# A change to a kernel

A Trainium2 kernel in raw Bass. Each change is traced through the code before it is run; then its result is given, and at the end why.

## The kernel

This version passes the check below. Parts that the changes do not touch are left out, as marked.

~~~python
from contextlib import ExitStack
import concourse.bass as bass
from concourse import mybir
F32 = mybir.dt.float32
F32R = mybir.dt.float32r
I32 = mybir.dt.int32
U32 = mybir.dt.uint32
ALU = mybir.AluOpType
ACT = mybir.ActivationFunctionType
P = 128
B, S, D = 4, 256, 256
T = B * S
NT = T // P
KD = D // P
HK, HV = 16, 32
REP = HV // HK
E, F = 8, 512
ES = 1024 // F
EA = E + ES
FJ = F // P
KS = 4
NBLK = 2 + 2 * REP
BH = B * REP
NM = BH * 2
C32, C64 = 32, 64
EC = 384
EPS_L2 = 1e-6
EPS_RMS = 1e-6
EPS_LN = 1e-5
LOG1P = 15
def at_least(eng, sem, per_group, group, count):
    value = group * per_group + count
    if isinstance(value, int) and value <= 0:
        return
    eng.wait_ge(sem, value)
def apart(eng, passed):
    eng.sem_inc(passed, 1)
def build(nc, x, w_heads, w_out, w_b, w_a, dt_bias, A_log, norm_w, router_w, w_up, w_down, out):
    n_dram = nc.dram_tensor("n_scratch", (4, REP * B * 3, C32, C32), F32).ap()
    r_dram = nc.dram_tensor("r_scratch", (4, 2 * REP * B, C32, C32), F32).ap()
    eg_dram = nc.dram_tensor("eg_scratch", (HK, REP * B * EC), F32).ap()
    with ExitStack() as ctx:
        def sb(name, shape, dt=F32, where=ctx):
            return where.enter_context(nc.sbuf_tensor(name, shape, dt))
        def sem(name, where=ctx):
            return where.enter_context(nc.semaphore(name))
        passed = sem("waits_passed")
        acc = sb("acc", [P, NT, D])
        xhi = sb("xhi", [P, KD, T], F32R)
        xlo = sb("xlo", [P, KD, T], F32R)
        start = sb("start", [P, EC])
        ident = start[:, 0:P]
        ones = sb("ones", [P, 1])
        beta = sb("beta", [P, HK, NT, REP])
        coef = sb("coef", [P, EA, NT])
        nwneg = sb("nwneg", [P, 1])
        wraw = sb("wraw", [P, KD * NBLK * P + (2 + REP) * KS])
        whi = [sb("whi0", [P, KD, NBLK * P], F32R)]
        wlo = [sb("wlo0", [P, KD, NBLK * P], F32R)]
        taps = [sb("taps0", [P, 2 + REP, KS])]
        head_w_in = sem("head_weights_in")
        head_w_hi = sem("head_hi_made")
        head_w_lo = sem("head_lo_made")
        with ExitStack() as c2:
            w1 = [sb(f"w1_{i}", [P, KD, 2 * F], F32, c2) for i in range(2)]
# ... lines 66 to 88 left out
            top = sb("top", [P, NT, 8], F32, c2)
# ... lines 90 to 101 left out
            pG = [c2.enter_context(nc.psum_tensor(f"pG{i}", [P, 512], F32)) for i in range(2)]
            pU = [c2.enter_context(nc.psum_tensor(f"pU{i}", [P, 512], F32)) for i in range(2)]
            pD = [c2.enter_context(nc.psum_tensor(f"pD{i}", [P, 2, D], F32)) for i in range(4)]
# ... lines 105 to 128 left out
            NH = 2 * FJ
            DVE_XN, ACT_STD = 2 * NT + 4, 1
            ACT_XT, ACT_XHI = ACT_STD + 4, ACT_STD + 8
            N_LO = DVE_XN + 4
            N_LG = N_LO + 3
            N_TOP = N_LG + 2 * NT + 2
            N_Y = N_TOP + 2 + 1
            N_ABS = N_Y + 1
            N_SP = N_ABS + 4 + 4 + (LOG1P - 3) // 2 + 4
            def hslot(j, par):
                return j if j else (0 if par == 0 else FJ)
            with nc.Block() as block:
# ... lines 141 to 143 left out
                    def load(e, par):
                        if not isinstance(e, int):
                            at_least(sp, w_hi, 2, e, -2)
                            apart(sp, passed)
                            at_least(sp, w_lo, 2, e, -2)
                            apart(sp, passed)
                        at_least(sp, w_in, 32, e, 0)
                        sp.dma_start(w1[par][:], w_up[bass.ds(e, 1)].rearrange("o p k f -> p (o k) f")).then_inc(w_in, 16)
                        sp.dma_start(w2[par][:], w_down[bass.ds(e, 1)].rearrange("o p k f -> p (o k) f")).then_inc(w_in, 16)
# ... lines 153 to 171 left out
                def _(gp):
                    gp.memset(start[:], 0.0).then_inc(pool, 1)
                    gp.memset(ones[:], 1.0).then_inc(pool, 1)
                    gp.memset(coef[:, E:EA, :], 1.0).then_inc(pool, 1)
                    gp.iota(iota_i[:], pattern=[[1, E]], base=0, channel_multiplier=0).then_inc(pool, 1)
# ... lines 177 to 180 left out
                    def split(e, par):
                        gp.wait_ge(w_in, e * 32 + 32)
                        at_least(gp, w_hi, 2, e, 2)
                        at_least(gp, down_full, 4, e, -4)
                        gp.tensor_tensor(w1lo[par][:], w1[par][:], w1hi[par][:].bitcast(F32), ALU.subtract).then_inc(w_lo, 1)
                        gp.tensor_tensor(w2lo[par][:], w2[par][:], w2hi[par][:].bitcast(F32), ALU.subtract).then_inc(w_lo, 1)
# ... lines 187 to 198 left out
                    def hi(e, par):
                        a.wait_ge(w_in, e * 32 + 32)
                        at_least(a, down_full, 4, e, -4)
                        a.copy(w1hi[par][:], w1[par][:]).then_inc(w_hi, 1)
                        a.copy(w2hi[par][:], w2[par][:]).then_inc(w_hi, 1)
                    def hidden(e, par, n):
                        j, half = n // 2, n % 2
                        a.wait_ge(gate_full, e * NH + n + 1)
                        at_least(a, hidden_made, NH, e, n - 1)
                        a.activation(sg[n % 2][:], pG[n % 2][:], ACT.Silu).then_inc(silu_made, 1)
                    def parts(e, par, n):
                        j, half = n // 2, n % 2
                        a.wait_ge(hidden_made, e * NH + n + 1)
                        at_least(a, down_full, 4, e, 0 if j else -4)
                        a.copy(hhi[:, hslot(j, par), half * 512:(half + 1) * 512], h32[n % 2][:]).then_inc(hhi_made, 1)
# ... lines 214 to 230 left out
                    def expert(e, par, more):
                        for n in range(NH):
                            hidden(e, par, n)
                            if n:
                                parts(e, par, n - 1)
                            if n == 1 and more:
                                hi(e + 1, 1 - par)
                            if isinstance(e, int) and e < 2:
                                setup(e, n)
                        parts(e, par, NH - 1)
# ... lines 241 to 259 left out
                def _(v):
                    def hidden(e, par, n):
                        v.wait_ge(up_full, e * NH + n + 1)
                        v.wait_ge(silu_made, e * NH + n + 1)
                        at_least(v, hhi_made, NH, e, n - 1)
                        at_least(v, hlo_made, NH, e, n - 1)
                        v.tensor_tensor(h32[n % 2][:], pU[n % 2][:], sg[n % 2][:], ALU.mult).then_inc(hidden_made, 1)
                    def parts(e, par, n):
                        j, half = n // 2, n % 2
                        v.wait_ge(hhi_made, e * NH + n + 1)
                        place = (slice(None), hslot(j, par), slice(half * 512, (half + 1) * 512))
                        v.tensor_tensor(hlo[place], h32[n % 2][:], hhi[place].bitcast(F32), ALU.subtract).then_inc(hlo_made, 1)
                    def add(e, par, n):
                        if n == 0:
                            if isinstance(e, int) and e == 0:
# ... lines 275 to 279 left out
                        for i in range(2):
                            t = 2 * n + i
                            at_least(v, down_added, NT, e, t + 1 - NT)
                            v.scalar_tensor_tensor(out=acc[:, t, :], in0=pD[n][:, i, :], scalar=cf[par][:, t:t + 1],
                                                   in1=acc[:, t, :], op0=ALU.mult, op1=ALU.add).then_inc(down_added, 1)
                    done = [N_LO]
                    def step(ins):
                        done[0] += 1
                        ins.then_inc(dve, 1)
                        v.wait_ge(dve, done[0])
                    def setup(e, n):
                        if (e, n) == (0, 0):
                            v.tensor_scalar(nwneg[:], nw[:], -1.0, None, ALU.mult).then_inc(dve, 1)
                            v.tensor_copy(iota_f[:], iota_i[:]).then_inc(dve, 1)
                            done[0] += 2
# ... lines 295 to 358 left out
                    v.wait_ge(dve, 2 * NT)
                    v.tensor_scalar(rstd[:], mv[:, :, 1], EPS_LN, None, ALU.add).then_inc(dve, 1)
                    v.wait_ge(act, ACT_STD)
                    v.reciprocal(rstd[:], rstd[:]).then_inc(dve, 1)
# ... lines 363 to 386 left out
                def _(te):
# ... lines 388 to 437 left out
                    def expert(e, par, before):
                        up(e, par, 0)
                        up(e, par, 1)
                        if before:
                            for n in range(4):
                                down(e - 1, 1 - par, n)
                        for n in range(2, NH):
                            up(e, par, n)
                    expert(0, 0, False)
                    expert(1, 1, True)
                    with te.Fori(1, EA // 2) as m:
                        expert(m * 2, 0, True)
                        expert(m * 2 + 1, 1, True)
                    for n in range(4):
                        down(EA - 1, 1, n)
        with ExitStack() as c3:
# ... lines 454 to 461 left out
            gated = sb("gated", [P, REP, T], F32, c3)
            sq = sb("sq", [P, BH, S], F32, c3)
            zs = [sb(f"zs{i}", [P, REP, T], F32, c3) for i in range(2)]
            vn = sb("vn", [P, NM, P], F32, c3)
            sk = sb("sk", [P, NT], F32, c3)
            sqe = [sb(f"sqe{i}", [P, NT], F32, c3) for i in range(2)]
            rk2 = sb("rk2", [P, NT], F32, c3)
            wneg = sb("wneg", [P, NT, REP], F32, c3)
            ssk = sb("ssk", [P, NT], F32, c3)
            nm = [sb(f"nm{i}", [P, BH, 2, EC], F32, c3) for i in range(2)]
            halves = [sb(f"halves{i}", [P, NM * C64], F32, c3) for i in range(2)]
            rb = halves[0][C64:P].rearrange("p (i c) -> p i c", c=C32)
            p2 = halves[0][0:C64].rearrange("p (m t) -> p m t", t=C64)
            prod = halves[1][C64:P, 0:256]
            t64 = halves[1][0:C64].rearrange("p (m t) -> p m t", t=C64)
            rf = sb("rf", [P, NM, P], F32, c3)
            an = sb("an", [P, NM, P], F32, c3)
            zz = an
            tc2 = sb("tc2", [P, NM, C32], F32, c3)
            p1 = sb("p1", [P, NM, C32], F32, c3)
            f2 = sb("f2", [P, NT, REP], F32, c3)
            fr = sb("fr", [P, NT, REP], F32, c3)
            pj = [c3.enter_context(nc.psum_tensor(f"pj{i}", [P, 2, S], F32)) for i in range(2)]
            pk1 = c3.enter_context(nc.psum_tensor("pk1", [P, 2, S], F32))
            pk2 = c3.enter_context(nc.psum_tensor("pk2", [P, 2, P], F32))
            ra = [c3.enter_context(nc.psum_tensor(f"ra{i}", [P, 512], F32)) for i in range(2)]
            rv = [c3.enter_context(nc.psum_tensor(f"rv{i}", [P, 512], F32)) for i in range(2)]
            wo_in = sem("w_out_in", c3)
            eg_in = sem("decays_in", c3)
            pj_full = sem("proj_full", c3)
            tap_made = sem("first_tap_made", c3)
            conv_step = sem("conv_step", c3)
            silu_made = sem("kqv_made", c3)
            z_made = sem("z_made", c3)
# ... lines 496 to 501 left out
            blocks_out_sem = sem("blocks_out", c3)
            r_out = sem("inverse_blocks_out", c3)
            rb_in = sem("blocks_in", c3)
            elim = sem("elimination_step", c3)
            back_in = sem("inverse_blocks_in", c3)
            tt_made = sem("block_transposes_made", c3)
            a_full = sem("ra_full", c3)
            a_free = sem("ra_emptied", c3)
            v_full = sem("rv_full", c3)
            v_free = sem("rv_emptied", c3)
            o_sq = sem("output_squared", c3)
            f_step = sem("norm_factor_step", c3)
            f_root = sem("norm_factor_root", c3)
            acc_step = sem("acc_first_head", c3)
            init = sem("heads_init", c3)
            out_sem = sem("out_written", c3)
            NELIM = 2 * (C32 - 2) + 1
            ORDER = ("K0 P4 P5 SA TR0 K1 SO P6 OUT0 OUT1 K2 TR1 TR2 TR3 P7 OUT2 P8 OUT3 P9 P10 OUT4 P11 LA1 K3 LA2 P0 P1 "
                     "LB1_0 LB1_1 LB2_0 LB2_1 OUT5 U1_0 OUT6 U1_1 OUT7 SQ N21_0 N21_1 U2_0 U2_1 P2 O0 VT0 O1 P3 VT1 O2 O3 "
                     "VT2 VT3").split()
            ORDER_A = ("P4 P5 TR0 S4 P6 W SO TR1 TR2 S5 P7 P8 TR3 P9 SQ S6 P10 LA1 P11 LA2 P0 LB1_0 LB1_1 S7 LB2_0 LB2_1 P1 "
                       "U1_0 SK U1_1 S0 U2_0 U2_1 P2 VT0 O0 S1 O1 P3 VT1 O2 O3 VT2 VT3 S2 S3").split()
            ORDER_V = ("K0 P4 K1 SO P5 P6 OUT0 OUT1 P7 OUT2 K2 LA1 K3 P0 OUT3 OUT4 OUT5 OUT6 OUT7 SQ N21_0 N21_1 P1 P2 O0 O1 "
                       "P3 O2 O3").split()
            RING_A = {"TR": 4, "LA1": 1, "LA2": 1, "LB1": 2, "LB2": 2, "U1": 2, "U2": 2, "VT": 4}
            RING_V = {"SQ": 1, "N21": 2, "O": 4, "SO": 1, "OUT": 8}
            def kind(item):
                return item.split("_")[0] if "_" in item else (item if item in ("LA1", "LA2", "SQ", "SK", "SO", "W") else item.rstrip("0123456789"))
            EARLY = {"W", "P0", "P1", "P2", "P3", "S0", "S1", "S2", "S3"}
            FRONT = {"P", "S", "SQ", "SK", "K", "VT"}
            TAIL = {"SA", "SO", "OUT"}
            VTAIL = RING_V["SO"] + RING_V["OUT"]
            AFIRST, VFIRST = RING_A["VT"], RING_V["SQ"]
            APER, VPER = sum(RING_A.values()), sum(RING_V.values())
            class Iteration:
                def __init__(self, b, odd, order, early=True, front=True, back=True, tail=True):
                    def present(order):
                        return [i for i in order if (early if i in EARLY else front if kind(i) in FRONT else
                                                    tail if kind(i) in TAIL else back)]
                    self.b, self.odd = b, odd
                    self.items = present(order)
                    def before(i):
                        if i < 0:
                            return 0, 0
                        v = VFIRST + VPER * i - (VTAIL if i else 0) - (RING_V["SQ"] if i == NG else 0)
                        return AFIRST + APER * i, v
                    counted = isinstance(b, int)
                    (aodd, vodd) = before(b if counted else odd + 2)
                    self.abase, self.vbase = (aodd, vodd) if counted else (AFIRST + APER * b, VFIRST + VPER * b - VTAIL)
                    ring_a = [i for i in present(ORDER) if kind(i) in RING_A]
                    ring_v = [i for i in present(ORDER) if kind(i) in RING_V]
                    self.apos = {i: n for n, i in enumerate(ring_a)}
                    self.vpos = {i: n for n, i in enumerate(ring_v)}
                    self.abank = {i: ra[(aodd + n) % 2] for n, i in enumerate(ring_a)}
                    self.vbank = {i: rv[(vodd + n) % 2] for n, i in enumerate(ring_v)}
                def a(self, item):
                    return self.abase + self.apos[item] + 1
                def v(self, item):
                    return self.vbase + self.vpos[item] + 1
                def a_before(self, item):
                    if isinstance(self.b, int) and self.b <= 0:
                        return AFIRST if self.b == 0 and kind(item) in FRONT else 0
                    return AFIRST + APER * (self.b - 1) + FULL_A[item] + 1
                def v_before(self, item):
                    if isinstance(self.b, int) and self.b <= 0:
                        return VFIRST if self.b == 0 and kind(item) in FRONT else 0
                    return VFIRST - VTAIL + VPER * (self.b - 1) + FULL_V[item] + 1
            FULL_A = {i: n for n, i in enumerate([i for i in ORDER if kind(i) in RING_A])}
            FULL_V = {i: n for n, i in enumerate([i for i in ORDER if kind(i) in RING_V])}
            NG = HK
            def iterations(eng, run, order):
                run(Iteration(-2, 0, [i for i in order if i != "W"], front=False, back=False, tail=False))
                run(Iteration(-1, 1, sorted(order, key=lambda i: kind(i) != "K"), back=False, tail=False))
                run(Iteration(0, 0, order, tail=False))
                with eng.Fori(0, (NG - 4) // 2) as m:
                    run(Iteration(m * 2 + 1, 1, order))
                    run(Iteration(m * 2 + 2, 0, order))
                run(Iteration(NG - 3, 1, order))
                run(Iteration(NG - 2, 0, order, early=False))
                run(Iteration(NG - 1, 1, order, early=False, front=False))
                run(Iteration(NG, 0, order, early=False, front=False, back=False))
            def number(item):
                return int(item.split("_")[1]) if "_" in item else int(item[len(kind(item)):])
            def piece(j):
                return (j % 2, j // 2) if j < 4 else (j // 2, j % 2)
            def group(it, j):
                return (it.b + 2, it.odd) if j < 4 else (it.b + 1, 1 - it.odd)
            def is_gate(j):
                return j >= 8
            def col(half_):
                return slice(half_ * 512, (half_ + 1) * 512)
            block = c3.enter_context(nc.Block())
            @block.sync
            def _(sp):
                def load_weights(n):
                    at_least(sp, head_w_hi, 1, n, 0)
                    apart(sp, passed)
                    at_least(sp, head_w_lo, 2, n, 0)
                    sp.dma_start(wraw[:], w_heads[bass.ds(n, 1)].rearrange("o p f -> p (o f)")).then_inc(head_w_in, 16)
                def load_decays(n):
                    at_least(sp, nm_made, 16, n, 0)
                    sp.dma_start(eg[:].rearrange("p r b s -> p (r b s)"),
                                 eg_dram[bass.ds(n, 1), :].rearrange("o n -> (o n)").partition_broadcast(P)).then_inc(eg_in, 16)
                def load_w_out(n, it):
                    sp.wait_ge(v_free, it.v("OUT7"))
                    apart(sp, passed)
                    sp.dma_start(wo[:], w_out[bass.ds(n, 1)].rearrange("o p r d -> p (o r) d")).then_inc(wo_in, 16)
# ... lines 609 to 637 left out
                def run(it):
# ... lines 639 to 649 left out
                    if "OUT7" in it.vpos and "O3" not in it.vpos:
                        out_v = out.rearrange("b (h p) d -> p (b h) d", p=P)
                        for t in range(0, NT, 4):
                            sp.wait_ge(v_free, it.v(f"OUT{t + 3}"))
                            sp.dma_start(out_v[:, t:t + 4, :], acc[:, t:t + 4, :]).then_inc(out_sem, 16)
                        sp.wait_ge(out_sem, 32)
                iterations(sp, run, ORDER_A + ORDER_V)
            @block.gpsimd
            def _(gp):
                def split_lo(n, par):
                    gp.wait_ge(head_w_in, 16 * n + 16)
                    at_least(gp, pj_full, 12, n, -12)
                    at_least(gp, conv_step, 24, n, -24)
                    at_least(gp, elim, NELIM, n, -NELIM)
                    apart(gp, passed)
                    gp.tensor_copy(taps[par][:], wraw[:, KD * NBLK * P:].rearrange("p (c k) -> p c k", k=KS)).then_inc(head_w_lo, 1)
                    gp.wait_ge(head_w_hi, n + 1)
                    gp.tensor_tensor(wlo[par][:], wraw[:, 0:KD * NBLK * P].rearrange("p (k f) -> p k f", k=KD),
                                     whi[par][:].bitcast(F32), ALU.subtract).then_inc(head_w_lo, 1)
                def eliminate(n, it):
# ... lines 670 to 675 left out
                    for t in range(C32 - 2, 0, -1):
# ... lines 677 to 679 left out
                        gp.tensor_tensor(tmp, rb[:, 0:t, t:t + 1].to_broadcast([4 * NM, t, w]),
                                         rb[:, t:t + 1, t + 1:].to_broadcast([4 * NM, t, w]), ALU.mult).then_inc(elim, 1)
                        gp.wait_ge(elim, n * NELIM + count + 1)
                        gp.tensor_tensor(rb[:, 0:t, t + 1:], rb[:, 0:t, t + 1:], tmp, ALU.add).then_inc(elim, 1)
                        count += 2
                gp.memset(rf[:], 0.0).then_inc(init, 1)
# ... lines 686 to 689 left out
                def run(it):
                    if "W" in it.items:
                        split_lo(it.b + 2, it.odd)
                    if "K3" in it.items:
                        eliminate(it.b + 1, it)
                iterations(gp, run, ["W", "K3"])
            @block.scalar
            def _(a):
                def split_hi(n, par):
                    a.wait_ge(head_w_in, 16 * n + 16)
                    at_least(a, pj_full, 12, n, -12)
                    a.copy(whi[par][:], wraw[:, 0:KD * NBLK * P].rearrange("p (k f) -> p k f", k=KD)).then_inc(head_w_hi, 1)
                def tap(n, par, j):
                    a.wait_ge(pj_full, 12 * n + j + 1)
                    if j == 0:
                        a.wait_ge(head_w_lo, 2 * n + 1)
                    at_least(a, silu_made, 8, n, j - 1)
                    a.activation(conv[j % 2][:], pj[j % 2][:], ACT.Copy,
                                 scale=taps[par][:, piece(j)[0], KS - 1:KS]).then_inc(tap_made, 1)
                def silu(n, it, q):
                    a.wait_ge(conv_step, 24 * n + 3 * (q + 1))
                    if q < 4:
                        blk, half = piece(q)
                        at_least(a, kk_full, B, n, 0)
                        at_least(a, sq_made, 1, n, 0)
                        a.activation(kq[:, 2 * half:2 * half + 2, blk, :], conv[q % 2][:], ACT.Silu).then_inc(silu_made, 1)
                    else:
                        at_least(a, a_full, 1, it.a_before("VT3"), 0)
                        a.activation(vT[:, q // 2 - 2, col(q % 2)], conv[q % 2][:].rearrange("p b s -> p (b s)"),
                                     ACT.Silu).then_inc(silu_made, 1)
                def gate(n, par, it, j):
                    at_least(a, v_free, 1, it.v_before("O3"), 0)
                    a.wait_ge(pj_full, 12 * n + j + 1)
                    a.activation(zs[par][:, (j - 8) // 2, col(j % 2)], pj[j % 2][:].rearrange("p b s -> p (b s)"),
                                 ACT.Silu).then_inc(z_made, 1)
                def run(it):
                    b, odd, items = it.b, it.odd, it.items
                    n, par = b + 1, 1 - odd
                    for item in items:
                        k = kind(item)
                        if item == "W":
                            split_hi(b + 2, odd)
                        elif k == "P":
                            j = number(item)
                            if is_gate(j):
                                gate(n, par, it, j)
                            else:
                                tap(*group(it, j), j)
                        elif k == "S":
                            silu(group(it, number(item))[0], it, number(item))
                        elif item == "SQ":
                            a.wait_ge(silu_made, 8 * n + 4)
                            if "SO" in it.vpos:
                                a.wait_ge(v_full, it.v("SO"))
                            a.activation(sq[:, 0:B, :], kq[:, :, 1, :], ACT.Square).then_inc(sq_made, 1)
                        elif item == "SK":
                            a.wait_ge(small, 16 * n + 14)
                            at_least(a, a_free, 1, it.a_before("VT3"), 0)
                            a.activation(ssk[:], sk[:], ACT.Sqrt).then_inc(sk_made, 1)
                        elif k == "TR":
                            i = number(item)
                            a.wait_ge(a_full, it.a(item))
                            a.copy(an[:, 4 * i:4 * i + 4, :].rearrange("p m t -> p (m t)"), it.abank[item][:]).then_inc(a_free, 1)
                        elif item == "LA1":
                            a.wait_ge(a_full, it.a(item))
                            bank = it.abank[item]
                            a.copy(p1[0:C32].rearrange("p m t -> p (m t)"), bank[0:C32, :])
                            a.copy(p1[C64:C64 + C32].rearrange("p m t -> p (m t)"), bank[C64:C64 + C32, :]).then_inc(a_free, 1)
                        elif item == "LA2":
                            a.wait_ge(a_full, it.a(item))
                            bank = it.abank[item][:].rearrange("p (m t) -> p m t", t=C32)
# ... lines 761 to 776 left out
                        elif k == "VT":
                            i = number(item)
                            a.wait_ge(a_full, it.a(item))
                            if i == 0:
                                a.wait_ge(sk_made, n + 1)
                            for r in range(REP):
                                for c in range(2):
                                    ins = a.activation(vn[:, c * BH + 2 * i + r, :], it.abank[item][:, (2 * r + c) * P:(2 * r + c + 1) * P],
                                                       ACT.Copy, scale=ssk[:, 2 * i + c:2 * i + c + 1])
                            ins.then_inc(a_free, 1)
                        elif k == "O":
                            i = number(item)
                            a.wait_ge(v_full, it.v(item))
                            a.activation(sq[:, 2 * i:2 * i + 2, :], it.vbank[item][:].rearrange("p (r s) -> p r s", r=2),
                                         ACT.Square).then_inc(o_sq, 1)
                        elif item == "SO":
                            a.wait_ge(v_free, it.v(item))
                            a.activation(fr[:], f2[:], ACT.Sqrt).then_inc(f_root, 1)
                iterations(a, run, ORDER_A)
            @block.vector
            def _(v):
                def convolve(n, par, j):
                    v.wait_ge(tap_made, 8 * n + j + 1)
                    for s in range(1, KS):
                        if s > 1:
                            v.wait_ge(conv_step, 24 * n + 3 * j + s - 1)
                        y = conv[j % 2][:, :, s:S]
                        v.scalar_tensor_tensor(out=y, in0=pj[j % 2][:, :, 0:S - s],
                                               scalar=taps[par][:, piece(j)[0], KS - 1 - s:KS - s], in1=y,
                                               op0=ALU.mult, op1=ALU.add).then_inc(conv_step, 1)
                def decays(n, par, b_):
                    count = 16 * n + 4 * b_
                    if b_ == 0:
                        v.wait_ge(eg_in, 16 * n + 16)
                    for r in range(REP):
                        decay = eg[:, r, b_, :]
                        v.tensor_tensor_scan(decay, decay, start[:], 0.0, ALU.mult, ALU.add).then_inc(decay_made, 1)
                    v.wait_ge(kk_full, B * n + b_ + 1)
                    for c, bank in ((0, pk1), (1, pk2)):
                        t = 2 * b_ + c
                        v.tensor_tensor_reduce(out=nm[par][:, REP * b_, 0, c * P:(c + 1) * P], in0=bank[:, 0, 0:P], in1=ident,
                                               scale=1.0, scalar=EPS_L2, op0=ALU.mult, op1=ALU.add,
                                               accum_out=sk[:, t:t + 1]).then_inc(small, 1)
                    two = slice(2 * b_, 2 * b_ + 2)
                    v.wait_ge(small, count + 2)
                    v.reciprocal(rk2[:, two], sk[:, two]).then_inc(small, 1)
                    v.wait_ge(small, count + 3)
                    v.scalar_tensor_tensor(out=wneg[:, two], in0=beta[:, bass.ds(n, 1), two, :].rearrange("p o t r -> p (o t) r"),
                                           scalar=-1.0, in1=rk2[:, two].unsqueeze(2).to_broadcast([P, 2, REP]),
                                           op0=ALU.mult, op1=ALU.mult).then_inc(small, 1)
                    v.wait_ge(small, count + 4)
                    for r in range(REP):
                        v.wait_ge(decay_made, 2 * B * n + 2 * b_ + r + 1)
                        bh = b_ * REP + r
                        for c, bank, lo, hi in ((0, pk1, 0, S), (1, pk2, S, EC)):
                            w = hi - lo
                            v.scalar_tensor_tensor(out=nm[par][:, bh, :, lo:hi], in0=bank[:], scalar=wneg[:, 2 * b_ + c, r:r + 1],
                                                   in1=eg[:, r, b_, lo:hi].unsqueeze(1).to_broadcast([P, 2, w]),
                                                   op0=ALU.mult, op1=ALU.mult).then_inc(nm_made, 1)
                def run(it):
                    b, odd, items = it.b, it.odd, it.items
                    n, par = b + 1, 1 - odd
                    if not isinstance(b, int) or b >= 0:
                        v.wait_ge(v_free, it.vbase)
                    for item in items:
                        k = kind(item)
                        if k == "P" and not is_gate(number(item)):
                            convolve(*group(it, number(item)), number(item))
                        elif item == "SQ":
                            v.wait_ge(v_full, it.v(item))
                            v.tensor_scalar(sqe[par][:], it.vbank[item][:, 0:NT], EPS_L2, EPS_RMS * P,
                                            ALU.add, ALU.mult).then_inc(v_free, 1)
                        elif k == "K":
                            decays(n, par, number(item))
                        elif item == "LA1":
                            v.wait_ge(back_in, 64 * b + 64)
                            v.transpose(t64[0:C32, :, 0:C32], rf[0:C32, :, 0:C32]).then_inc(tt_made, 1)
                            v.transpose(t64[C32:C64, :, C32:C64], rf[C32:C64, :, C32:C64]).then_inc(tt_made, 1)
                            v.transpose(tc2[C64:C64 + C32], rf[C64:C64 + C32, :, C64:C64 + C32]).then_inc(tt_made, 1)
                        elif k == "N21":
                            i = number(item)
                            v.wait_ge(v_full, it.v(item))
                            part = vn[:, BH + 4 * i:BH + 4 * i + 4, :]
                            v.tensor_tensor(part, it.vbank[item][:].rearrange("p (m t) -> p m t", t=P), part, ALU.add).then_inc(v_free, 1)
                        elif k == "O":
                            i = number(item)
                            if i == 0:
                                v.wait_ge(z_made, 4 * b + 4)
                                if "OUT7" in it.vpos:
                                    v.wait_ge(v_full, it.v("OUT7"))
                            v.wait_ge(o_sq, 4 * b + i + 1)
                            v.scalar_tensor_tensor(out=gated[:, :, i * S:(i + 1) * S],
                                                   in0=it.vbank[item][:].rearrange("p (r s) -> p r s", r=2),
                                                   scalar=nwneg[:, 0:1], in1=zs[odd][:, :, i * S:(i + 1) * S],
                                                   op0=ALU.mult, op1=ALU.mult).then_inc(v_free, 1)
                        elif item == "SO":
                            v.wait_ge(v_full, it.v(item))
                            v.scalar_tensor_tensor(out=f2[:], in0=it.vbank[item][:, 0:NT * REP].rearrange("p (t r) -> p t r", r=REP),
                                                   scalar=1.0 / P, in1=sqe[par][:].unsqueeze(2).to_broadcast([P, NT, REP]),
                                                   op0=ALU.mult, op1=ALU.add).then_inc(v_free, 1)
                        elif k == "OUT":
                            t = number(item)
                            if t == 0:
                                v.wait_ge(f_root, b)
                                v.reciprocal(fr[:], fr[:]).then_inc(f_step, 1)
                                v.wait_ge(f_step, b)
                            v.wait_ge(v_full, it.v(item))
                            bank = it.vbank[item]
                            v.scalar_tensor_tensor(out=acc[:, t, :], in0=bank[:, 0:D], scalar=fr[:, t, 0:1], in1=acc[:, t, :],
                                                   op0=ALU.mult, op1=ALU.add).then_inc(acc_step, 1)
                            v.wait_ge(acc_step, NT * (b - 1) + t + 1)
                            v.scalar_tensor_tensor(out=acc[:, t, :], in0=bank[:, D:2 * D], scalar=fr[:, t, 1:2], in1=acc[:, t, :],
                                                   op0=ALU.mult, op1=ALU.add).then_inc(v_free, 1)
                iterations(v, run, ORDER_V)
            @block.tensor
            def _(te):
                def project(n, par, j):
# ... lines 894 to 898 left out
                    elif is_gate(j - 2):
                        te.wait_ge(z_made, 4 * n + j - 9)
                    else:
                        te.wait_ge(conv_step, 24 * n + 3 * (j - 1))
                    blk, half = piece(j)
# ... lines 904 to 910 left out
                def fill_a(it, item, after=None):
                    place = it.apos[item] - 1 if after is None else max(it.apos[item] - 1, it.apos[after] + 1)
                    at_least(te, a_free, 1, it.abase, place)
                    return it.abank[item]
                def fill_v(it, item, after=None):
                    place = it.vpos[item] - 1 if after is None else max(it.vpos[item] - 1, it.vpos[after] + 1)
                    at_least(te, v_free, 1, it.vbase, place)
                    return it.vbank[item]
                def diagonal(par, m):
                    return nm[par][:, m % BH, 0, S * (m // BH):S * (m // BH) + P]
                def run(it):
                    b, odd, items = it.b, it.odd, it.items
                    n, par = b + 1, 1 - odd
                    for item in items:
                        k = kind(item)
                        if k == "P":
                            project(*group(it, number(item)), number(item))
                        elif item == "SQ":
                            bank = fill_v(it, item)
                            te.wait_ge(sq_made, n + 1)
                            for t in range(NT):
                                ins = te.matmul(bank[:, t:t + 1], sq[:, t // 2, t % 2 * P:t % 2 * P + P], ones[:],
                                                start=True, stop=True)
                            ins.then_inc(v_full, 1)
                        elif k == "K":
                            i = number(item)
                            at_least(te, nm_made, 16, n, 4 * i)
                            te.wait_ge(silu_made, 8 * n + 2 + i // 2 * 2)
                            te.matmul(pk1[:].rearrange("p w s -> p (w s)"), kq[:, i, 0, 0:P],
                                      kq[:, i, :, :].rearrange("p w s -> p (w s)"), start=True, stop=True)
                            te.matmul(pk2[:], kq[:, i, 0, P:S], kq[:, i, :, P:S], start=True, stop=True).then_inc(kk_full, 1)
                        elif k == "VT":
                            i = number(item)
                            te.wait_ge(silu_made, 8 * n + 8)
                            bank = fill_a(it, item)
# ... lines 946 to 950 left out
                        elif k == "TR":
# ... lines 952 to 956 left out
                            ins.then_inc(a_full, 1)
                        elif item == "LA1":
                            if isinstance(b, int) and b == 0:
                                te.wait_ge(init, 3)
                            te.wait_ge(back_in, 64 * b + 64)
                            bank = fill_a(it, item, "TR3")
                            apart(te, passed)
                            for m in range(NM):
                                for r in (0, C64):
                                    ins = te.matmul(bank[r:r + C32, m * C32:(m + 1) * C32], an[r + C32:r + C64, m, r:r + C32],
                                                    rf[r + C32:r + C64, m, r + C32:r + C64], start=True, stop=True,
                                                    tile_position=(r + C32, r))
                            ins.then_inc(a_full, 1)
                        elif item == "LA2":
                            te.wait_ge(tt_made, 3 * b + 3)
                            bank = fill_a(it, item, "LA1")
                            apart(te, passed)
                            for m in range(NM):
                                c = slice(m * C32, (m + 1) * C32)
                                te.matmul(bank[0:C32, c], t64[0:C32, m, 0:C32], p1[0:C32, m, :], start=True, stop=True)
                                te.matmul(bank[C32:C64, c], p1[0:C32, m, :], t64[0:C32, m, 0:C32], start=True, stop=True,
                                          tile_position=(0, C32))
                                ins = te.matmul(bank[C64:C64 + C32, c], tc2[C64:C64 + C32, m, :], p1[C64:C64 + C32, m, :],
                                                start=True, stop=True, tile_position=(C64, C64))
                            ins.then_inc(a_full, 1)
                        elif k == "LB1":
                            i = number(item)
                            bank = fill_a(it, item, "LA2")
                            apart(te, passed)
                            for m in range(8 * i, 8 * i + 8):
                                ins = te.matmul(bank[0:C64, m % 8 * C64:(m % 8 + 1) * C64], an[C64:P, m, 0:C64],
                                                rf[C64:P, m, C64:P], start=True, stop=True, tile_position=(C64, 0))
                            ins.then_inc(a_full, 1)
                        elif k == "LB2":
# ... lines 991 to 993 left out
                            for m in range(8 * i, 8 * i + 8):
                                ins = te.matmul(bank[0:C64, m % 8 * C64:(m % 8 + 1) * C64], t64[:, m, :], p2[:, m, :],
                                                start=True, stop=True)
                            ins.then_inc(a_full, 1)
                        elif k in ("U1", "U2"):
                            i, c = number(item), int(k == "U2")
                            if c == 1:
                                te.wait_ge(v_free, it.v(f"N21_{i}"))
                            bank = fill_a(it, item, "LB2_1" if c == 0 else None)
                            for q in range(4):
                                m = c * BH + 4 * i + q
                                ins = te.matmul(bank[:, q * P:(q + 1) * P], rf[:, m, :], vn[:, m, :], start=True, stop=True)
                            ins.then_inc(a_full, 1)
                        elif k == "N21":
                            i = number(item)
                            te.wait_ge(a_free, it.a(f"U1_{i}"))
                            bank = fill_v(it, item)
                            for q in range(4):
                                s = 4 * i + q
                                ins = te.matmul(bank[:, q * P:(q + 1) * P], nm[odd][:, s, 0, P:S], zz[:, s, :], start=True, stop=True)
                            ins.then_inc(v_full, 1)
                        elif k == "O":
                            i = number(item)
                            te.wait_ge(a_free, it.a("U2_1"))
                            bank = fill_v(it, item)
                            for r in range(REP):
                                s = i * REP + r
                                te.matmul(bank[:, r * S:(r + 1) * S], zz[:, s, :], nm[odd][:, s, 1, 0:S], start=True, stop=False)
                                ins = te.matmul(bank[:, r * S + P:(r + 1) * S], zz[:, BH + s, :], nm[odd][:, s, 1, S:EC],
                                                start=False, stop=True)
                            ins.then_inc(v_full, 1)
                        elif item in ("SA", "SO"):
                            te.wait_ge(o_sq, 4 * (b - 1) + (2 if item == "SA" else 4))
                            bank = fill_v(it, "SO") if item == "SA" else it.vbank[item]
                            for t in range(0, NT // 2) if item == "SA" else range(NT // 2, NT):
                                for r in range(REP):
                                    ins = te.matmul(bank[:, t * REP + r:t * REP + r + 1], sq[:, t // 2 * 2 + r, t % 2 * P:t % 2 * P + P],
                                                    ones[:], start=True, stop=True)
                            if item == "SO":
                                ins.then_inc(v_full, 1)
                        elif k == "OUT":
                            t = number(item)
                            te.wait_ge(wo_in, 16 * (b - 1) + 16)
                            bank = fill_v(it, item)
                            for r in range(REP):
                                ins = te.matmul(bank[:, r * D:(r + 1) * D], gated[:, r, t * P:(t + 1) * P], wo[:, r, :],
                                                start=True, stop=True)
                            ins.then_inc(v_full, 1)
                iterations(te, run, ORDER)
def kernel(L0_attn_hidden_states, L0_attn_w_qkv, L0_attn_w_z, L0_attn_w_b, L0_attn_w_a, L0_attn_w_out, L0_attn_conv_w,
           L0_attn_dt_bias, L0_attn_A_log, L0_attn_norm_weight, L0_ffn_router_w, L0_ffn_w1, L0_ffn_w2, L0_ffn_w_gate,
           L0_ffn_w_up, L0_ffn_w_down):
# ... lines 1046 to 1048 left out
    def blocks(w, first, count):
        w = np.asarray(w)[:, first * P:(first + HK * count) * P]
        return w.reshape(KD, P, HK, count, P).transpose(2, 1, 0, 3, 4)
    def conv_blocks(w, first, count):
        return np.asarray(w)[first * P:(first + HK * count) * P].reshape(HK, count, P, KS).transpose(0, 2, 1, 3)
# ... lines 1054 to 1071 left out
    args = {name: nc.dram_tensor(name, a.shape, mybir.dt.from_np(a.dtype), kind="ExternalInput").ap()
            for name, a in arrays.items()}
    out = nc.dram_tensor("out", (B, S, D), F32, kind="ExternalOutput").ap()
# ... lines 1075 to 1078 left out
~~~

## The check

Each version is built for the chip and then run in the instruction-level simulator with its race detector on. The run must end, and the outputs must be finite and agree with the reference within bounds. A version can fail by a data race, a semaphore race, a deadlock, NaN or inf, wrong values, a read of memory that it has not written, or a refusal by the build. The simulator fills memory that was never written with NaN and refuses most reads of bytes that still belong to an earlier tile.

## Change 1, to the kernel above

~~~diff
--- before.py
+++ after.py
@@ -50,7 +50,7 @@
         xlo = sb("xlo", [P, KD, T], F32R)
         start = sb("start", [P, EC])
         ident = start[:, 0:P]
-        ones = sb("ones", [P, 1])
+        ones = sb("ones", [P, C32])
         beta = sb("beta", [P, HK, NT, REP])
         coef = sb("coef", [P, EA, NT])
         nwneg = sb("nwneg", [P, 1])
@@ -480,6 +480,8 @@
             tc2 = sb("tc2", [P, NM, C32], F32, c3)
             p1 = sb("p1", [P, NM, C32], F32, c3)
             f2 = sb("f2", [P, NT, REP], F32, c3)
+            qsum = sb("qsum", [P, NT, C32], F32, c3)
+            osum = sb("osum", [P, NT * REP, C32], F32, c3)
             fr = sb("fr", [P, NT, REP], F32, c3)
             pj = [c3.enter_context(nc.psum_tensor(f"pj{i}", [P, 2, S], F32)) for i in range(2)]
             pk1 = c3.enter_context(nc.psum_tensor("pk1", [P, 2, S], F32))
@@ -511,12 +513,14 @@
             v_free = sem("rv_emptied", c3)
             o_sq = sem("output_squared", c3)
             f_step = sem("norm_factor_step", c3)
+            q_turned = sem("query_sums_turned", c3)
+            o_turned = sem("output_sums_turned", c3)
             f_root = sem("norm_factor_root", c3)
             acc_step = sem("acc_first_head", c3)
             init = sem("heads_init", c3)
             out_sem = sem("out_written", c3)
             NELIM = 2 * (C32 - 2) + 1
-            ORDER = ("K0 P4 P5 SA TR0 K1 SO P6 OUT0 OUT1 K2 TR1 TR2 TR3 P7 OUT2 P8 OUT3 P9 P10 OUT4 P11 LA1 K3 LA2 P0 P1 "
+            ORDER = ("K0 P4 P5 TR0 K1 SO P6 OUT0 OUT1 K2 TR1 TR2 TR3 P7 OUT2 P8 OUT3 P9 P10 OUT4 P11 LA1 K3 LA2 P0 P1 "
                      "LB1_0 LB1_1 LB2_0 LB2_1 OUT5 U1_0 OUT6 U1_1 OUT7 SQ N21_0 N21_1 U2_0 U2_1 P2 O0 VT0 O1 P3 VT1 O2 O3 "
                      "VT2 VT3").split()
             ORDER_A = ("P4 P5 TR0 S4 P6 W SO TR1 TR2 S5 P7 P8 TR3 P9 SQ S6 P10 LA1 P11 LA2 P0 LB1_0 LB1_1 S7 LB2_0 LB2_1 P1 "
@@ -529,7 +533,7 @@
                 return item.split("_")[0] if "_" in item else (item if item in ("LA1", "LA2", "SQ", "SK", "SO", "W") else item.rstrip("0123456789"))
             EARLY = {"W", "P0", "P1", "P2", "P3", "S0", "S1", "S2", "S3"}
             FRONT = {"P", "S", "SQ", "SK", "K", "VT"}
-            TAIL = {"SA", "SO", "OUT"}
+            TAIL = {"SO", "OUT"}
             VTAIL = RING_V["SO"] + RING_V["OUT"]
             AFIRST, VFIRST = RING_A["VT"], RING_V["SQ"]
             APER, VPER = sum(RING_A.values()), sum(RING_V.values())
@@ -844,8 +848,10 @@
                             convolve(*group(it, number(item)), number(item))
                         elif item == "SQ":
                             v.wait_ge(v_full, it.v(item))
-                            v.tensor_scalar(sqe[par][:], it.vbank[item][:, 0:NT], EPS_L2, EPS_RMS * P,
-                                            ALU.add, ALU.mult).then_inc(v_free, 1)
+                            v.transpose(qsum[:], it.vbank[item][:, 0:NT * C32].rearrange("p (t x) -> p t x", x=C32)
+                                        ).then_inc(q_turned, 1)
+                            v.wait_ge(q_turned, n + 1)
+                            v.tensor_scalar(sqe[par][:], qsum[:, :, 0], EPS_L2, EPS_RMS * P, ALU.add, ALU.mult).then_inc(v_free, 1)
                         elif k == "K":
                             decays(n, par, number(item))
                         elif item == "LA1":
@@ -871,9 +877,14 @@
                                                    op0=ALU.mult, op1=ALU.mult).then_inc(v_free, 1)
                         elif item == "SO":
                             v.wait_ge(v_full, it.v(item))
-                            v.scalar_tensor_tensor(out=f2[:], in0=it.vbank[item][:, 0:NT * REP].rearrange("p (t r) -> p t r", r=REP),
-                                                   scalar=1.0 / P, in1=sqe[par][:].unsqueeze(2).to_broadcast([P, NT, REP]),
-                                                   op0=ALU.mult, op1=ALU.add).then_inc(v_free, 1)
+                            v.transpose(osum[:], it.vbank[item][:].rearrange("p (t x) -> p t x", x=C32)).then_inc(o_turned, 1)
+                            v.wait_ge(o_turned, b)
+                            for r in range(REP):
+                                ins = v.scalar_tensor_tensor(out=f2[:, :, r].rearrange("p (i c) -> p i c", c=2),
+                                                             in0=osum[:, :, 0].rearrange("p (i r c) -> p i r c", r=REP, c=2)[:, :, r, :],
+                                                             scalar=1.0 / P, in1=sqe[par][:].rearrange("p (i c) -> p i c", c=2),
+                                                             op0=ALU.mult, op1=ALU.add)
+                            ins.then_inc(v_free, 1)
                         elif k == "OUT":
                             t = number(item)
                             if t == 0:
@@ -928,9 +939,10 @@
                         elif item == "SQ":
                             bank = fill_v(it, item)
                             te.wait_ge(sq_made, n + 1)
-                            for t in range(NT):
-                                ins = te.matmul(bank[:, t:t + 1], sq[:, t // 2, t % 2 * P:t % 2 * P + P], ones[:],
-                                                start=True, stop=True)
+                            for c in range(0, P, C32):
+                                ins = te.matmul(bank[c:c + C32, 0:NT * C32], ones[:],
+                                                sq[:, 0:B, :].rearrange("p b (t x) -> p (b t) x", x=P)[:, :, c:c + C32],
+                                                start=True, stop=True, tile_position=(0, c))
                             ins.then_inc(v_full, 1)
                         elif k == "K":
                             i = number(item)
@@ -1022,15 +1034,14 @@
                                 ins = te.matmul(bank[:, r * S + P:(r + 1) * S], zz[:, BH + s, :], nm[odd][:, s, 1, S:EC],
                                                 start=False, stop=True)
                             ins.then_inc(v_full, 1)
-                        elif item in ("SA", "SO"):
-                            te.wait_ge(o_sq, 4 * (b - 1) + (2 if item == "SA" else 4))
-                            bank = fill_v(it, "SO") if item == "SA" else it.vbank[item]
-                            for t in range(0, NT // 2) if item == "SA" else range(NT // 2, NT):
-                                for r in range(REP):
-                                    ins = te.matmul(bank[:, t * REP + r:t * REP + r + 1], sq[:, t // 2 * 2 + r, t % 2 * P:t % 2 * P + P],
-                                                    ones[:], start=True, stop=True)
-                            if item == "SO":
-                                ins.then_inc(v_full, 1)
+                        elif item == "SO":
+                            te.wait_ge(o_sq, 4 * (b - 1) + 4)
+                            bank = fill_v(it, item)
+                            for c in range(0, P, C32):
+                                ins = te.matmul(bank[c:c + C32, :], ones[:],
+                                                sq[:].rearrange("p m (t x) -> p (m t) x", x=P)[:, :, c:c + C32],
+                                                start=True, stop=True, tile_position=(0, c))
+                            ins.then_inc(v_full, 1)
                         elif k == "OUT":
                             t = number(item)
                             te.wait_ge(wo_in, 16 * (b - 1) + 16)
~~~

### Trace

1. Hunks in order.
   - `ones` grows from `[P, 1]` to `[P, C32]`.
   - `qsum` `[P, NT, C32]` and `osum` `[P, NT * REP, C32]` are added in SBUF, scope `c3`.
   - Semaphores `q_turned` and `o_turned` are added.
   - `SA` leaves `ORDER` and `TAIL`.
   - Vector `SQ` transposes PSUM to `qsum`, waits, then makes `sqe[par]`.
   - Vector `SO` transposes a whole `rv` bank to `osum`, waits, then runs two instructions into `f2`.
   - Tensor `SQ` and `SO` become four matmuls each, with `ones` stationary, `sq` moving and column tiles at 0, 32, 64, 96.

2. `ones`. `gp.memset(ones[:], 1.0)` covers the whole tensor, so all 32 columns are written under that name before the second block. Uses of `ones` in the left-out lines cannot be judged. In the printed lines only the two rewritten places read it.

3. Tensor `SQ` shapes. `sq[:, 0:B, :]` is `[128, 4, 256]`. With x = 128 it becomes `[128, 8, 128]`, and the cut gives `[128, 8, 32]`, which is 256 moving columns. The output is `bank[c:c + 32, 0:256]`. For c = 0, every row i of column 32t+x holds the sum for token 128t+x; for c = 96, token 128t+96+x. The index t = 2b + half agrees with the old `sq[:, t // 2, t % 2 * P ...]`.

4. Tensor `SO` shapes. `sq[:]` gives `[128, 16, 32]` per c, which is 512 columns, exactly one 2 KiB bank. The middle index is 2m + c' with m = 2i + r, so 4i + 2r + c'. The reader splits `(i r c)` with r = c = 2 in the same order and writes `f2[:, 2i + c, r]`. For i = 3, r = 1, c = 1 the index is 15 and the target is `f2[:, 7, 1]`, as before.

5. Are four column tiles in one bank safe? The Trainium skill's PSUM page states that different column tiles may use one bank at once on disjoint partitions, and that a starting matmul clears bits only in the quadrants it writes. All four use row position 0 with K = 128, so different row tiles do not meet here. Each start partition equals its column position. Matmuls complete in program order, so the increment on the last covers the other three.

6. Vector transposes. `v.transpose` on 3-D fp32 views is already used at `LA1`. The source here is PSUM, readable by this engine, and the destination is SBUF. Each 32×32 block turns in its own partition group: `qsum[c + x, t, i] = bank[c + i, 32t + x]`. Column 0 is therefore the wanted sum, and all 256 columns read were written by the four matmuls.

7. Semaphore `q_turned`. `SQ` is a `FRONT` item. It first runs at b = -1, n = 0: the count becomes 1 and the wait is for 1. In the loop at b = 7, n = 8, both are 9. The last is b = 14, n = 15, value 16. Only this engine increments it, and the wait closes the read after write on `qsum`.

8. Semaphore `o_turned`. `SO` first runs at b = 1, because iteration 0 has `tail=False`: count 1, wait 1. At b = 8 it is 8, and at b = 16 it is 16. Does the single `v_free` on the second `f2` instruction cover the first? The vector queue is strict FIFO and the next instruction starts only when the pipe is empty, so `a.activation(fr[:], f2[:], ...)` sees both halves.

9. Removal of `SA`. The waits that leave are `o_sq >= 4(b-1)+2` and its bank fill. `SO` keeps `4(b-1)+4` and now calls `fill_v(it, "SO")` itself. Its ring position is 0, so the wait is `v_free >= vbase - 1`, which means O2 of the previous head has left the same bank. `SA` was never in `RING_V`, so `VPER` and the bank parity do not move. The scalar engine's rewrite of `sq` still waits `v_full` at `SO`.

10. Reuse of `qsum` and `osum`. Only the vector engine touches them. At b = 0 `v.wait_ge(v_free, it.vbase)` asks for 1, which the previous `tensor_scalar` supplied. Later iterations wait for larger counts, so no overwrite overtakes a read.

11. Space. The growth per partition is 124 for `ones`, 1024 for `qsum` and 2048 for `osum`: 3196 bytes. Does it fit? Outer tensors before the change: `acc`, `xhi`, `xlo` 24576; `start` 1536; `ones` 4; `beta` 1024; `coef` 320; `nwneg` 4; `wraw` 1552 × 4 = 6208; `whi0`, `wlo0` 12288; `taps0` 64. The sum is 46024.

12. Printed `c3` tensors before the change: `gated` 8192, `sq` 8192, `zs` 16384, `vn` 8192; `sk`, `sqe`, `rk2`, `wneg`, `ssk` 224; `nm` 49152; `halves` 8192; `rf`, `an` 16384; `tc2`, `p1` 4096; `f2`, `fr` 128. The sum is 119136. Tensors of `c2` have been released by then.

13. Lines 454 to 461 are left out, but the names used without a printed definition fix their smallest sizes. The second `whi` and `wlo` take 12288 and the second `taps` 64. Two `conv` of `[P, 2, S]` take 4096. `kq` `[P, 4, 2, 256]` takes 8192. `vT` `[P, 2, 1024]` takes 8192. `eg` `[P, 2, 4, 384]` takes 12288. `wo` `[P, 2, 256]` takes 2048. The sum is 47168. These are eight names for eight lines.

14. Could they be views of other storage? They stand before every printed `c3` tensor, so only outer tensors could back them. The large outer ones (`acc`, `xhi`, `xlo`, `wraw`, the first weight pair) are all in use through the head loop. A saving of that kind is improbable, though the lines are unseen.

15. The total before is 46024 + 119136 + 47168 = 212328 bytes. The Trainium skill's SBUF page gives 224 KiB active less 16 KiB of descriptor scratch, about 208 KiB = 212992 bytes. The old version fits with 664 bytes left, and rounding `ones` and `nwneg` up to 32 bytes each does not alter that. After the change the total is 215524 bytes, 2532 over the limit. Even `osum` alone would exceed the spare room.

16. Weighing. Arithmetic, bank use, semaphore values and ordering all close. The fault is allocation: `qsum` and `osum` do not fit beside the existing `c3` tensors, and it is met while the kernel is built, before any instruction runs. What remains open is the exact usable limit and the eight unseen lines. The forecast is a refusal by the build for lack of SBUF space.

Verdict before the run: the build refuses it (chance of passing: 13 in 100).

### Result

The version was refused by the build.

~~~text
AssertionError: ran out of SBUF while allocating tensor qsum (dt.float32[128, 8, 32]); need 1024B, have 416B (base=228928, top=229344)
  line 1086, in kernel: build(nc, out=out, **args)
  line 483, in build: qsum = sb("qsum", [P, NT, C32], F32, c3)
  line 44, in sb: return where.enter_context(nc.sbuf_tensor(name, shape, dt))
~~~

## Trying a fix

Step 15 found this: the new tensors overfill SBUF. The message stops at `qsum`, which needs 1024 bytes where 416 remain; `osum` and `fr` would ask for 2112 more. Both must borrow idle storage: `tc2` has exactly `osum`'s shape and is dead at both uses.

~~~diff
--- before.py
+++ after.py
@@ -481,6 +481,6 @@
             p1 = sb("p1", [P, NM, C32], F32, c3)
             f2 = sb("f2", [P, NT, REP], F32, c3)
-            qsum = sb("qsum", [P, NT, C32], F32, c3)
-            osum = sb("osum", [P, NT * REP, C32], F32, c3)
+            qsum = tc2[:, 0:NT, :]
+            osum = tc2
             fr = sb("fr", [P, NT, REP], F32, c3)
             pj = [c3.enter_context(nc.psum_tensor(f"pj{i}", [P, 2, S], F32)) for i in range(2)]
~~~

Only `fr`, 64 bytes, then needs the 416. Tensor `LA2` reads `tc2` before the `SQ` and next `SO` matmuls whose `v_full` the vector engine awaits. `f_root` separates `SO` from the `LA1` overwrite, and the iteration's `v_free` wait separates `SQ` from `SO`. The risks are a use of `tc2` in left-out lines and faults the refusal hid: flat outputs against three-dimensional moving operands, or the full-height PSUM transposes. The ordering is firm, those forms less so. Chance of passing: 73 in 100.

The patched version passed the check.

The pass confirms that views of `tc2` cure the shortage and that the change's matmul and transpose forms hold in the simulator; the patched version was not run on a chip. No wait is added and nothing of the change is given up. "Both must borrow" is too strong: freeing 2720 bytes elsewhere would also do. That `tc2` is "dead at both uses" was partly a guess at left-out lines; the check reported no conflict.

## Why change 1 failed

The rule that decides the case is the allocator's, shown by the message: a tensor is placed only if it fits between `base` and `top` in each partition. The Trainium skill's SBUF page explains the ceiling, since 224 KiB is active and `top` lies just under it, with the descriptor scratch counted as used. Before the change, `SQ` and `SO` read their sums from PSUM straight into `sqe` and `f2`, so no staging tensor needed room.

On a chip. The build refuses this version, so no program exists and nothing reaches a chip.

The trace in hindsight. The forecast was right. Steps 11 to 15 decided it, by adding up the partition in bytes; the total in step 13 rested on left-out lines, inferred from use.

Step 15's "664 bytes left" and "2532 over the limit" are inexact. The free space in the message already counts the larger `ones`, with `fr` still to come, so the shortfall is 2720 bytes and the old spare was at most 476.

Step 8's "the next instruction starts only when the pipe is empty" is too strong: the Trainium skill's VectorE page says a next op that is not held starts earlier.

The refusal settles step 16's doubt whether the limit and the unseen lines leave room. The patched version's pass bears out its claim that arithmetic, bank use, semaphore values and ordering close, as far as the check tests them.

To carry over. When a change adds SBUF tensors to a nearly full kernel, add up every live tensor per partition in bytes, inferring unseen shapes from use, and compare with 224 KiB less the 16 KiB scratch. If the new tensors become views of an existing buffer instead, check that each view is written only after the buffer's last reader, and that each later writer of that buffer waits for the last reader of the view.
